# Reworked tail of the last batch's down projection: new order of the closing matmuls, and the final row tile finished, scaled, added and stored in two column halves

A Trainium2 kernel in raw Bass, reviewed for correctness before it was run.

## The reference

~~~python
import numpy as np
import jax
import jax.numpy as jnp
def _softmax(x, axis=-1):
    return jax.nn.softmax(x, axis=axis)
def _gelu(x):
    return jax.nn.gelu(x, approximate=True)
def _silu(x):
    return jax.nn.silu(x)
def _sigmoid(x):
    return jax.nn.sigmoid(x)
def _layernorm(x, axis=-1, eps=1e-05):
    m = jnp.mean(x, axis=axis, keepdims=True)
    v = jnp.var(x, axis=axis, keepdims=True)
    return (x - m) / jnp.sqrt(v + eps)
def _scatter_add(tgt, idx, src, axis=0):
    return tgt.at[idx].add(src)
def _segment_sum(src, seg, n):
    return jax.ops.segment_sum(src, seg, n)
kernel_name = 'mk_flamingo_gated_d1_seqx_r4_6e7309'
def setup_inputs(seed: int=0):
    np.random.seed(seed)
    _w = jnp.asarray
    def _rec_inputs():
        import jax
        import jax.numpy as jnp
        _rk = jax.random.key(seed)
        x = -0.0005207 + 1.001 * jax.random.normal(jax.random.fold_in(_rk, 1), (4, 512, 512), jnp.float32)
        _lenS = 512 - jax.random.randint(jax.random.fold_in(_rk, 7), (4,), 0, max(1, 512 // 4) + 1, jnp.int32)
        _lenS2 = 512 - jax.random.randint(jax.random.fold_in(_rk, 8), (4,), 0, max(1, 512 // 4) + 1, jnp.int32)
        _ctx_2048P = jax.random.normal(jax.random.fold_in(_rk, 12), (4, 16, 512), jnp.float32)
        _ctx_2048c = jax.random.dirichlet(jax.random.fold_in(_rk, 512), 0.3 * jnp.ones((16,), jnp.float32), (4, 512))
        _ctx_2048t = jnp.einsum('bsk,bkd->bsd', _ctx_2048c, _ctx_2048P)
        _ctx_2048t = _ctx_2048t * jax.lax.rsqrt(jnp.mean(jnp.square(_ctx_2048t)) + 1e-12) * 0.953939
        ctx_2048 = -5.72187e-05 + 0.999849 * (_ctx_2048t + 0.3 * jax.random.normal(jax.random.fold_in(_rk, 612), (4, 512, 512), jnp.float32))
        _validS = jnp.arange(512)[None, :] < _lenS[:, None]
        _validS2 = jnp.arange(512)[None, :] < _lenS2[:, None]
        _causal = jnp.tril(jnp.ones((512, 512), dtype=bool))
        mask_BxSx4224_bf0 = jnp.logical_not(jnp.ones((4, 512, 1056), dtype=bool))
        _g = jax.random.normal(jax.random.fold_in(_rk, 9001), (2, 1), jnp.float32)
        _g = jnp.sign(_g) * jnp.maximum(jnp.abs(_g), 1.0) + (_g == 0) * 1.0
        g_xattn = _g[0]
        g_ffn = _g[1]
        return (x, ctx_2048, mask_BxSx4224_bf0, g_xattn, g_ffn)
    x, ctx_2048, mask_BxSx4224_bf0, g_xattn, g_ffn = _rec_inputs()
    def _L0_xattn_setup():
        import jax, jax.numpy as jnp
        import numpy as np
        import math
        DIM = 512
        B, Q_LEN, KV_LEN = (8, 128, 1024)
        key = jax.random.key(seed)
        ks = jax.random.split(key, 8)
        x = jax.random.normal(ks[0], (B, Q_LEN, DIM), dtype=jnp.float32)
        mask = jnp.zeros((B, Q_LEN, KV_LEN + Q_LEN), dtype=bool)
        k_cache = jax.random.normal(ks[1], (B, KV_LEN, DIM), dtype=jnp.float32)
        v_cache = jax.random.normal(ks[2], (B, KV_LEN, DIM), dtype=jnp.float32)
        scale = 1.0 / math.sqrt(DIM)
        wq = jax.random.normal(ks[3], (DIM, DIM), dtype=jnp.float32) * scale
        wk = jax.random.normal(ks[4], (DIM, DIM), dtype=jnp.float32) * scale
        wv = jax.random.normal(ks[5], (DIM, DIM), dtype=jnp.float32) * scale
        wo = jax.random.normal(ks[6], (DIM, DIM), dtype=jnp.float32) * scale
        return {'x': x, 'mask': mask, 'k_cache': k_cache, 'v_cache': v_cache, 'wq': wq, 'wk': wk, 'wv': wv, 'wo': wo}
    _L0_xattn_all = _L0_xattn_setup()
    _L0_xattn_in = {k: v for k, v in _L0_xattn_all.items() if k in ('wq', 'wk', 'wv', 'wo')}
    del _L0_xattn_all
    def _L0_ffn_setup():
        import jax, jax.numpy as jnp
        import numpy as np
        @jax.custom_vjp
        def ste_sign(x):
            return jnp.sign(x)
        def _ste_fwd(x):
            return (jnp.sign(x), None)
        def _ste_bwd(_, g):
            return (g,)
        ste_sign.defvjp(_ste_fwd, _ste_bwd)
        D_MODEL = 512
        D_HIDDEN = 2048
        key = jax.random.key(seed)
        k_x, k_up, k_dn = jax.random.split(key, 3)
        x = jax.random.normal(k_x, (2, 512, D_MODEL), dtype=jnp.float32)
        up_weight = jax.random.normal(k_up, (D_HIDDEN, D_MODEL), dtype=jnp.float32) * 0.02
        down_weight = jax.random.normal(k_dn, (D_MODEL, D_HIDDEN), dtype=jnp.float32) * 0.02
        up_scale = jnp.ones((D_HIDDEN,), dtype=jnp.float32)
        down_scale = jnp.ones((D_MODEL,), dtype=jnp.float32)
        output_scale = jnp.ones((1,), dtype=jnp.float32)
        return {'x': x, 'up_weight': up_weight, 'down_weight': down_weight, 'up_scale': up_scale, 'down_scale': down_scale, 'output_scale': output_scale}
    _L0_ffn_all = _L0_ffn_setup()
    _L0_ffn_in = {k: v for k, v in _L0_ffn_all.items() if k in ('up_weight', 'down_weight', 'up_scale', 'down_scale', 'output_scale')}
    del _L0_ffn_all
    return {'x': x, 'ctx_2048': ctx_2048, 'mask_BxSx4224_bf0': mask_BxSx4224_bf0, 'g_xattn': g_xattn, 'g_ffn': g_ffn, 'L0_xattn_wq': _L0_xattn_in['wq'], 'L0_xattn_wk': _L0_xattn_in['wk'], 'L0_xattn_wv': _L0_xattn_in['wv'], 'L0_xattn_wo': _L0_xattn_in['wo'], 'L0_ffn_up_weight': _L0_ffn_in['up_weight'], 'L0_ffn_down_weight': _L0_ffn_in['down_weight'], 'L0_ffn_up_scale': _L0_ffn_in['up_scale'], 'L0_ffn_down_scale': _L0_ffn_in['down_scale'], 'L0_ffn_output_scale': _L0_ffn_in['output_scale']}
def reference(x, ctx_2048, mask_BxSx4224_bf0, g_xattn, g_ffn, L0_xattn_wq, L0_xattn_wk, L0_xattn_wv, L0_xattn_wo, L0_ffn_up_weight, L0_ffn_down_weight, L0_ffn_up_scale, L0_ffn_down_scale, L0_ffn_output_scale):
    import jax
    import jax.numpy as jnp
    def _L0_xattn_ref(x, mask, k_cache, v_cache, wq, wk, wv, wo):
        import jax, jax.numpy as jnp
        import numpy as np
        import math
        DIM = 512
        B, Q_LEN, KV_LEN = (8, 128, 1024)
        q = jnp.einsum('bsd,ed->bse', x, wq)
        k_new = jnp.einsum('bsd,ed->bse', x, wk)
        v_new = jnp.einsum('bsd,ed->bse', x, wv)
        k = jnp.concatenate([k_cache, k_new], axis=1)
        v = jnp.concatenate([v_cache, v_new], axis=1)
        scale = 1.0 / math.sqrt(q.shape[-1])
        scores = jnp.einsum('bqd,bkd->bqk', q, k) * scale
        attn = jax.nn.softmax(scores, axis=-1)
        out = jnp.einsum('bqk,bkd->bqd', attn, v)
        return jnp.einsum('bqd,ed->bqe', out, wo)
    def _L0_ffn_ref(x, up_weight, down_weight, up_scale, down_scale, output_scale):
        import jax, jax.numpy as jnp
        import numpy as np
        @jax.custom_vjp
        def ste_sign(x):
            return jnp.sign(x)
        def _ste_fwd(x):
            return (jnp.sign(x), None)
        def _ste_bwd(_, g):
            return (g,)
        ste_sign.defvjp(_ste_fwd, _ste_bwd)
        D_MODEL = 512
        D_HIDDEN = 2048
        up_w = ste_sign(up_weight)
        down_w = ste_sign(down_weight)
        hidden = jnp.einsum('bsd,hd->bsh', x, up_w) * up_scale
        hidden = jax.nn.relu(hidden)
        out = jnp.einsum('bsh,dh->bsd', hidden, down_w) * down_scale
        return out * output_scale
    x = x + jnp.tanh(g_xattn[0]) * _L0_xattn_ref(_layernorm(x, axis=-1), mask_BxSx4224_bf0, ctx_2048, ctx_2048, L0_xattn_wq, L0_xattn_wk, L0_xattn_wv, L0_xattn_wo)
    x = x + jnp.tanh(g_ffn[0]) * _L0_ffn_ref(_layernorm(x, axis=-1), L0_ffn_up_weight, L0_ffn_down_weight, L0_ffn_up_scale, L0_ffn_down_scale, L0_ffn_output_scale)
    return x
_drawn_inputs = setup_inputs
def setup_inputs(seed=0):
    import zlib
    import numpy as np
    out = dict(_drawn_inputs(seed))
    spreads = {'L0_ffn_up_scale': (1.0, 0.2), 'L0_ffn_down_scale': (1.0, 0.2)}
    factors = {}
    for name, (base, spread) in spreads.items():
        noise = np.random.default_rng([zlib.crc32(name.encode()), seed]).standard_normal(out[name].shape)
        drawn = base * np.exp(spread * noise) if base else spread * noise
        out[name] = jnp.asarray(drawn.astype(out[name].dtype))
    for name, factor in factors.items():
        out[name] = (out[name] * factor).astype(out[name].dtype)
    return out
~~~

## The kernel before

This version passed the check below.

~~~python
from contextlib import ExitStack
import concourse.bass as bass
from concourse import mybir
F32 = mybir.dt.float32
F32R = mybir.dt.float32r
ALU = mybir.AluOpType
ACT = mybir.ActivationFunctionType
AX = mybir.AxisListType
P = 128
HI, LO = 0, 1
PASSES = ((HI, HI), (HI, LO), (LO, HI))
def gated_block(nc, x, ctx_kv, ctx_turned, g_xattn, g_ffn, wk, wq, wv, wo, ffn_w, up_scale, down_scale,
                output_scale, out):
    BATCH, ROWS, DIM = x.shape
    HC = ffn_w.shape[0]
    RT = ROWS // P
    DC = DIM // P
    KEYS = ctx_kv.shape[1] + ROWS
    KC = KEYS // P
    EPS = 1e-5
    SCALE = float(DIM) ** -0.5
    assert RT == 4 and DC == 4 and KC == 8 and HC == 16 and BATCH == 4
    W_K, W_Q, W_V, W_O = range(4)
    TURNS_BATCH = 2 * RT + RT
    TURNS_ALL = RT + TURNS_BATCH * BATCH
    PROJS_FIRST = 2 * DC
    PROJS_BATCH = 4 * 4
    PROJS_ALL = PROJS_FIRST + PROJS_BATCH * (BATCH - 1) + 2 * 4
    SPLIT = {W_K: 0, W_Q: DC, W_O: 2 * DC, W_V: 3 * DC}
    def turn0(b):
        return RT + TURNS_BATCH * b
    def proj0(b):
        return PROJS_FIRST + PROJS_BATCH * b
    row_tiles = "(r p) d -> p r d"
    x_v = x.rearrange("b (r p) d -> b p r d", p=P)
    ctx_v = ctx_kv.rearrange("b (r p) d -> b p r d", p=P)
    ctx_turned_v = ctx_turned.rearrange("b (c p) k -> b p c k", p=P)
    out_v = out.rearrange("b (r p) d -> p (b r) d", p=P)
    with ExitStack() as stack:
        def sb(name, shape, dt=F32):
            return stack.enter_context(nc.sbuf_tensor(name, shape, dt))
        def pb(name, shape):
            return stack.enter_context(nc.psum_tensor(name, shape, F32))
        def sem(name):
            return stack.enter_context(nc.semaphore(name))
        rows = sb("rows", [P, BATCH * RT, DIM])
        weights = sb("weights", [P, 4, 2, DC, DIM], F32R)
        four_x = sb("four_x", [P, 4, 2, DC, ROWS], F32R)
        xT, qT = four_x[:, 0], four_x[:, 1]
        ctx_side = four_x[:, 2]
        new_side = four_x[:, 3]
        probsT = sb("probsT", [P, 2, KC, ROWS], F32R)
        probs = sb("probs", [P, 2, KEYS])
        raw_ctx = sb("raw_ctx", [P, RT, DIM])
        raw_w = sb("raw_w", [P, 2, DIM])
        normed = sb("normed", [P, RT, DIM])
        out_gain = sb("out_gain", [P, DIM])
        ident = sb("ident", [P, P])
        hid_gain = sb("hid_gain", [P, HC])
        stats = sb("stats", [P, RT, 6])
        mean_var = sb("mean_var", [P, RT, 2])
        var_eps = sb("var_eps", [P, RT])
        minus_half = sb("minus_half", [P, RT])
        eps = sb("eps", [P, RT])
        rstd = sb("rstd", [P, RT])
        neg_max = sb("neg_max", [P, RT])
        row_sum = sb("row_sum", [P, RT])
        row_inv = sb("row_inv", [P, RT])
        row_gain = sb("row_gain", [P, RT])
        gates_raw = sb("gates_raw", [P, 3])
        gates = sb("gates", [P, 2])
        ffn_gain = sb("ffn_gain", [P, 1])
        raw_of = {W_K: rows[:, RT:2 * RT, :], W_Q: rows[:, 2 * RT:3 * RT, :], W_V: rows[:, 3 * RT:4 * RT, :],
                  W_O: probs[:, :, :].rearrange("p s (k n) -> p (s k) n", n=DIM)}
        signs = weights[:, :, :, :, :].rearrange("p w s c n -> p (w s c n)").rearrange(
            "p (j k n) -> p j k n", j=HC, k=2)
        hid = probs[:, :, :].rearrange("p s (k n) -> p (s k) n", n=ROWS)
        scaled = raw_ctx
        HR = 4
        hid_split = probsT[:, :, :, :].rearrange("p s k n -> p (s k) n").rearrange(
            "p (k s) n -> p k s n", s=2)
        score = [pb(f"score{i}", [P, 2, 512]) for i in range(2)]
        proj = pb("proj", [P, 2, 512])
        turn = pb("turn", [P, 2, 512])
        def wide(r):
            return score[r // 2][:, r % 2, :]
        def turn_bank(n):
            return wide(n) if n < RT else turn[:, n % 2, :]
        small_in, ctx_in, out_stored = map(sem, ("small_in", "ctx_in", "out_stored"))
        x0_in = [sem(f"x0_in{i}") for i in range(RT)]
        x_in = {b: sem(f"x_in{b}") for b in range(1, BATCH)}
        wk_in = [sem(f"wk_in{i}") for i in range(DC)]
        w_in = {w: sem(f"w_in{w}") for w in (W_Q, W_V, W_O)}
        signs_in = sem("signs_in")
        ident_zero, ident_ready, half_ready = map(sem, ("ident_zero", "ident_ready", "half_ready"))
        tanh_done, gain_done = sem("tanh_done"), sem("gain_done")
        w_hi, w_ready = sem("w_hi"), sem("w_ready")
        turned, turn_hi, turn_lo = map(sem, ("turned", "turn_hi", "turn_lo"))
        proj_done, proj_hi, proj_lo = map(sem, ("proj_done", "proj_hi", "proj_lo"))
        scored, max_done, exp_done = map(sem, ("scored", "max_done", "exp_done"))
        ctx_hi, ctx_ready = sem("ctx_hi"), sem("ctx_ready")
        stats_done, meanvar_done, eps_done, rstd_done, normed_done = map(sem, (
            "stats_done", "meanvar_done", "eps_done", "rstd_done", "normed_done"))
        inv_done, rowgain_done = sem("inv_done"), sem("rowgain_done")
        wo_done, attended = sem("wo_done"), sem("attended")
        signs_ready = sem("signs_ready")
        up_done, relu_done, hid_hi, hid_ready = map(sem, ("up_done", "relu_done", "hid_hi", "hid_ready"))
        down_done, acc_out, acc_scaled, out_ready = map(sem, ("down_done", "acc_out", "acc_scaled", "out_ready"))
        odd_scaled, pool_scaled, pool_out_ready = map(sem, ("odd_scaled", "pool_scaled", "pool_out_ready"))
        last_scaled = sem("last_scaled")
        LAST = RT * (BATCH - 1)
        LAST_DOWNS = [(j, r) for r in (0, 1) for j in (HC - 3, HC - 2)] + [(HC - 1, 0), (HC - 1, 1)] + [
            (j, r) for r in (2, 3) for j in (HC - 3, HC - 2, HC - 1)]
        def last_down(r):
            return RT * (HC * BATCH - 3) + LAST_DOWNS.index((HC - 1, r)) + 1
        LAST_POOL, LAST_DVE = 1, (0, 2, 3)
        def turned_split(b):
            return 2 * b
        def values_split(b):
            return 2 * b + 1
        block = stack.enter_context(nc.Block())
        @block.sync
        def _(sp):
            def load_signs(j):
                if j >= 1:
                    sp.wait_ge(signs_ready, j)
                sp.dma_start(raw_w[:, :, :], ffn_w[j]).then_inc(signs_in, 16)
            sp.dma_start(rows[:, 0, :], x_v[0, :, 0, :]).then_inc(x0_in[0], 16)
            sp.dma_start(rows[:, 1, :], x_v[0, :, 1, :]).then_inc(x0_in[1], 16)
            sp.dma_start(rows[:, 2, :], x_v[0, :, 2, :]).then_inc(x0_in[2], 16)
            sp.dma_start(rows[:, 3, :], x_v[0, :, 3, :]).then_inc(x0_in[3], 16)
            for e in range(1, DC):
                sp.dma_start(raw_of[W_K][:, e, :], wk[:, e].rearrange("p c n -> p (c n)")).then_inc(wk_in[e], 16)
            sp.dma_start(raw_of[W_Q], wq.rearrange("p e c n -> p e (c n)")).then_inc(w_in[W_Q], 16)
            sp.dma_start(raw_ctx[:, :, :], ctx_turned_v[0]).then_inc(ctx_in, 16)
            sp.dma_start(raw_of[W_O], wo.rearrange(row_tiles, p=P)).then_inc(w_in[W_O], 16)
            sp.dma_start(raw_of[W_V], wv.rearrange(row_tiles, p=P)).then_inc(w_in[W_V], 16)
            for i, g in enumerate((g_xattn, g_ffn, output_scale)):
                sp.dma_start(gates_raw[:, i:i + 1], g.rearrange("(a n) -> a n", a=1).broadcast_to([P, 1])
                             ).then_inc(small_in, 16)
            sp.dma_start(out_gain[:, :], down_scale.rearrange("(a n) -> a n", a=1).broadcast_to([P, DIM])
                         ).then_inc(small_in, 16)
            sp.dma_start(hid_gain[:, :], up_scale).then_inc(small_in, 16)
            load_signs(0)
            sp.wait_ge(w_ready, SPLIT[W_K] + DC)
            sp.dma_start(rows[:, RT:2 * RT, :], x_v[1]).then_inc(x_in[1], 16)
            sp.wait_ge(w_ready, SPLIT[W_Q] + DC)
            sp.dma_start(rows[:, 2 * RT:3 * RT, :], x_v[2]).then_inc(x_in[2], 16)
            sp.wait_ge(ctx_ready, turned_split(0) + 1)
            sp.dma_start(raw_ctx[:, :, :], ctx_v[0]).then_inc(ctx_in, 16)
            sp.wait_ge(w_ready, SPLIT[W_V] + DC)
            sp.dma_start(rows[:, 3 * RT:4 * RT, :], x_v[3]).then_inc(x_in[3], 16)
            for b in range(1, BATCH):
                sp.wait_ge(ctx_ready, values_split(b - 1) + 1)
                sp.dma_start(raw_ctx[:, :, :], ctx_turned_v[b]).then_inc(ctx_in, 16)
                sp.wait_ge(ctx_ready, turned_split(b) + 1)
                sp.dma_start(raw_ctx[:, :, :], ctx_v[b]).then_inc(ctx_in, 16)
            for j in range(1, HC):
                load_signs(j)
            for t in range(BATCH * RT - RT):
                sp.wait_ge(out_ready, t + 1)
                sp.dma_start(out_v[:, t, :], rows[:, t, :]).then_inc(out_stored, 16)
            for r in (0, 2, LAST_POOL, 3):
                if r == LAST_POOL:
                    sp.wait_ge(pool_out_ready, 1)
                else:
                    sp.wait_ge(out_ready, RT * (BATCH - 1) + LAST_DVE.index(r) + 1)
                sp.dma_start(out_v[:, LAST + r, :], rows[:, LAST + r, :]).then_inc(out_stored, 16)
            sp.wait_ge(out_stored, 16 * BATCH * RT)
        @block.gpsimd
        def _(pool):
            pool.memset(ident[:, :], 0.0).then_inc(ident_zero, 1)
            pool.memset(minus_half[:, :], -0.5).then_inc(half_ready, 1)
            pool.memset(eps[:, :], EPS).then_inc(half_ready, 1)
            pool.wait_ge(ident_zero, 1)
            pool.affine_select(out=ident[:, :], in_=ident[:, :], compare_op=ALU.not_equal, fill=1.0, base=0,
                               pattern=[[-1, P]], channel_multiplier=1).then_inc(ident_ready, 1)
            pool.wait_ge(half_ready, 2)
            def inverse_std(n):
                pool.wait_ge(meanvar_done, RT * n + RT)
                pool.tensor_tensor(var_eps[:, :], mean_var[:, :, 1], eps[:, :], ALU.add).then_inc(eps_done, 1)
                pool.wait_ge(eps_done, n + 1)
                pool.tensor_tensor(rstd[:, :], var_eps[:, :], minus_half[:, :], ALU.pow).then_inc(rstd_done, 1)
            def weight_low(w, i):
                pool.wait_ge(w_hi, SPLIT[w] + i + 1)
                pool.tensor_tensor(weights[:, w, LO, i, :], raw_of[w][:, i, :], weights[:, w, HI, i, :].bitcast(F32),
                                   ALU.subtract).then_inc(w_ready, 1)
            def context_low(n):
                pool.wait_ge(ctx_hi, n + 1)
                pool.tensor_tensor(ctx_side[:, LO], raw_ctx[:, :, :], ctx_side[:, HI].bitcast(F32),
                                   ALU.subtract).then_inc(ctx_ready, 1)
            weight_low(W_K, 0)
            inverse_std(0)
            pool.wait_ge(normed_done, RT)
            for i in range(1, DC):
                weight_low(W_K, i)
            for i in range(DC):
                weight_low(W_Q, i)
            context_low(turned_split(0))
            for i in range(DC):
                weight_low(W_O, i)
            for i in range(DC):
                weight_low(W_V, i)
            for b in range(BATCH):
                inverse_std(b + 1)
                context_low(values_split(b))
                if b + 1 < BATCH:
                    context_low(turned_split(b + 1))
            for n in range(BATCH + 1, 2 * BATCH):
                inverse_std(n)
            pool.wait_ge(acc_out, 2 * (BATCH - 1) + 1)
            pool.tensor_tensor(scaled[:, LAST_POOL, :], scaled[:, LAST_POOL, :], out_gain[:, :], ALU.mult
                               ).then_inc(pool_scaled, 1)
            pool.wait_ge(pool_scaled, 1)
            pool.tensor_tensor(rows[:, LAST + LAST_POOL, :], rows[:, LAST + LAST_POOL, :], scaled[:, LAST_POOL, :],
                               ALU.add).then_inc(pool_out_ready, 1)
        @block.tensor
        def _(pe):
            def turn_job(n, tiles):
                if n >= RT:
                    pe.wait_ge(turn_lo, n - 1)
                bank = turn_bank(n)
                for k, tile in enumerate(tiles):
                    last = pe.transpose(bank[:, k * P:(k + 1) * P], tile, ident[:, :])
                last.then_inc(turned, 1)
            def cols(src):
                return [src[:, k * P:(k + 1) * P] for k in range(4)]
            def product(bank, lhs, rhs, start, stop):
                for i, (l, r) in enumerate(PASSES):
                    last = pe.matmul(bank, lhs(l), rhs(r), start=start and i == 0, stop=stop and i == 2)
                return last
            def proj_job(n, terms):
                if n >= 2:
                    pe.wait_ge(proj_lo, n - 1)
                for i, (lhs, rhs) in enumerate(terms):
                    last = product(proj[:, n % 2, :], lhs, rhs, i == 0, i == len(terms) - 1)
                last.then_inc(proj_done, 1)
            def out_of(buf, c, lo, hi):
                return lambda s: buf[:, s, c, lo:hi]
            def feature_major(w, e):
                return [(out_of(weights[:, w], e, c * P, (c + 1) * P), out_of(xT, c, 0, ROWS)) for c in range(DC)]
            def v_terms(r):
                return [(out_of(xT, c, r * P, (r + 1) * P), out_of(weights[:, W_V], c, 0, DIM)) for c in range(DC)]
            def attn_terms(e):
                new = [(out_of(new_side, r, e * P, (e + 1) * P), out_of(probsT, DC + r, 0, ROWS)) for r in range(RT)]
                old = [(out_of(ctx_side, r, e * P, (e + 1) * P), out_of(probsT, r, 0, ROWS)) for r in range(RT)]
                return new, old
            def scores(b, t):
                if t >= 2:
                    pe.wait_ge(exp_done, RT * b + t - 1)
                if t == 0:
                    pe.wait_ge(ctx_ready, turned_split(b) + 1)
                for half, side in enumerate((ctx_side, new_side)):
                    for c in range(DC):
                        if t == 0 and half == 0:
                            pe.wait_ge(proj_lo, proj0(b) - DC + c + 1)
                        last = product(score[t % 2][:, half, :], out_of(qT, c, t * P, (t + 1) * P),
                                       out_of(side, c, 0, ROWS), c == 0, c == DC - 1)
                last.then_inc(scored, 1)
            def turn_probs(b, t):
                pe.wait_ge(exp_done, RT * b + t + 1)
                for half in range(2):
                    turn_job(turn0(b) + 2 * t + half, cols(probs[:, t % 2, half * 512:(half + 1) * 512]))
            def turn_next_rows(b, r):
                pe.wait_ge(normed_done, RT * (b + 1) + r + 1)
                turn_job(turn0(b) + 2 * RT + r, cols(normed[:, r, :]))
            def batch(b):
                last_batch = b + 1 == BATCH
                for t in range(RT):
                    scores(b, t)
                    if t >= 1:
                        turn_probs(b, t - 1)
                n = proj0(b)
                if b == 0:
                    pe.wait_ge(w_ready, SPLIT[W_V] + DC)
                proj_job(n, v_terms(0))
                proj_job(n + 1, v_terms(1))
                turn_probs(b, RT - 1)
                proj_job(n + 2, v_terms(2))
                proj_job(n + 3, v_terms(3))
                pe.wait_ge(turn_lo, turn0(b) + 2 * RT)
                for e in range(DC):
                    new, old = attn_terms(e)
                    pe.wait_ge(proj_lo, n + 4 + e - 1)
                    for i, (lhs, rhs) in enumerate(new):
                        if e == 0:
                            pe.wait_ge(proj_lo, n + i + 1)
                        product(proj[:, e % 2, :], lhs, rhs, i == 0, False)
                    if e == 0:
                        pe.wait_ge(ctx_ready, values_split(b) + 1)
                    for i, (lhs, rhs) in enumerate(old):
                        last = product(proj[:, e % 2, :], lhs, rhs, False, i == RT - 1)
                    last.then_inc(proj_done, 1)
                    if e in (1, 2):
                        turn_next_rows(b, 2 * (e - 1))
                        turn_next_rows(b, 2 * (e - 1) + 1)
                for c in range(DC):
                    pe.wait_ge(proj_lo, n + 4 + c + 1)
                    for r in range(RT):
                        if c == 0 and r in (0, 2):
                            pe.wait_ge(exp_done, RT * b + RT)
                        last = product(wide(r), out_of(qT, c, r * P, (r + 1) * P),
                                       out_of(weights[:, W_O], c, 0, DIM), c == 0, c == DC - 1)
                        if c == DC - 1:
                            last.then_inc(wo_done, 1)
                if not last_batch:
                    pe.wait_ge(turn_lo, turn0(b) + 3 * RT)
                    for e in range(DC):
                        proj_job(n + 8 + e, feature_major(W_K, e))
                    for e in range(DC):
                        proj_job(n + 12 + e, feature_major(W_Q, e))
                    pe.wait_ge(attended, RT * (b + 1))
            pe.wait_ge(ident_ready, 1)
            for r in range(RT):
                pe.wait_ge(normed_done, r + 1)
                turn_job(r, cols(normed[:, r, :]))
            pe.wait_ge(turn_lo, RT)
            for m, w in enumerate((W_K, W_Q)):
                for e in range(DC):
                    pe.wait_ge(w_ready, SPLIT[w] + e + 1)
                    proj_job(DC * m + e, feature_major(w, e))
            for b in range(BATCH):
                batch(b)
            def up(c, j):
                g = HC * c + j
                if c == 0:
                    pe.wait_ge(signs_ready, j + 1)
                if g < 2:
                    pe.wait_ge(proj_lo, PROJS_ALL)
                else:
                    pe.wait_ge(relu_done, g - 1)
                for k in range(DC):
                    for s in (HI, LO):
                        last = pe.matmul(proj[:, j % 2, :], signs[:, j, 0, k * P:(k + 1) * P], four_x[:, c, s, k, :],
                                         start=(k == 0 and s == HI), stop=(k == DC - 1 and s == LO))
                last.then_inc(up_done, 1)
            def down(c, j, tiles=range(RT)):
                g = HC * c + j
                pe.wait_ge(hid_ready, g + 1)
                for r in tiles:
                    if j == 0 and c == 0:
                        pe.wait_ge(attended, RT * (BATCH - 1) + r + 1)
                    elif j == 0:
                        pe.wait_ge(acc_out if r % 2 else acc_scaled, 2 * (c - 1) + r // 2 + 1)
                    for s in (HI, LO):
                        last = pe.matmul(wide(r), hid_split[:, j % HR, s, r * P:(r + 1) * P], signs[:, j, 1, :],
                                         start=(j == 0 and s == HI), stop=(j == HC - 1 and s == LO))
                    last.then_inc(down_done, 1)
            def turn_next_block(c, r):
                pe.wait_ge(normed_done, RT * (BATCH + c + 1) + r + 1)
                turn_job(TURNS_ALL + RT * c + r, cols(normed[:, r, :]))
            for c in range(BATCH):
                pe.wait_ge(turn_lo, TURNS_ALL + RT * c)
                for j in range(HC):
                    up(c, j)
                    if j >= 2 and not (c == BATCH - 1 and j == HC - 1):
                        down(c, j - 2)
                    elif j < 2 and c > 0:
                        down(c - 1, HC - 2 + j)
                    if c < BATCH - 1 and 8 <= j < 12:
                        turn_next_block(c, j - 8)
            for j, r in LAST_DOWNS:
                down(BATCH - 1, j, tiles=[r])
        @block.scalar
        def _(act):
            def four(bank):
                return bank.rearrange("p (k n) -> p k n", n=P)
            def weight_high(w, i):
                if w == W_K:
                    act.wait_ge(wk_in[i], 16)
                elif i == 0:
                    act.wait_ge(w_in[w], 16)
                act.activation(weights[:, w, HI, i, :], raw_of[w][:, i, :], ACT.Copy).then_inc(w_hi, 1)
            def context_high(n):
                act.wait_ge(ctx_in, 16 * (n + 1))
                act.activation(ctx_side[:, HI], raw_ctx[:, :, :], ACT.Copy).then_inc(ctx_hi, 1)
            def turn_out(n, dst):
                act.wait_ge(turned, n + 1)
                act.activation(dst, four(turn_bank(n)), ACT.Copy).then_inc(turn_hi, 1)
            def proj_out(n, dst, scale=1.0):
                act.wait_ge(proj_done, n + 1)
                act.activation(dst, proj[:, n % 2, :], ACT.Copy, scale=scale).then_inc(proj_hi, 1)
            def exponentials(b, t):
                act.wait_ge(max_done, RT * b + t + 1)
                act.activation(probs[:, t % 2, :], score[t % 2][:, :, :].rearrange("p a n -> p (a n)"), ACT.Exp,
                               bias=neg_max[:, t:t + 1], accum_out=row_sum[:, t:t + 1]).then_inc(exp_done, 1)
            def probs_out(b, t):
                for half in range(2):
                    turn_out(turn0(b) + 2 * t + half, probsT[:, HI, 4 * half:4 * half + 4, t * P:(t + 1) * P])
            def take_signs(j):
                act.wait_ge(signs_in, 16 * (j + 1))
                act.activation(signs[:, j], raw_w[:, :, :], ACT.Sign).then_inc(signs_ready, 1)
            def rows_out(n, r, dst):
                turn_out(n, dst[:, HI, :, r * P:(r + 1) * P])
            def batch(b):
                last_batch = b + 1 == BATCH
                n, m = turn0(b), proj0(b)
                if b == 0:
                    act.wait_ge(w_ready, SPLIT[W_O] + DC)
                for t in range(RT):
                    exponentials(b, t)
                    if t >= 1:
                        probs_out(b, t - 1)
                    if last_batch:
                        take_signs(t)
                context_high(values_split(b))
                proj_out(m, new_side[:, HI, 0, :])
                proj_out(m + 1, new_side[:, HI, 1, :])
                probs_out(b, RT - 1)
                if last_batch:
                    take_signs(4)
                proj_out(m + 2, new_side[:, HI, 2, :])
                proj_out(m + 3, new_side[:, HI, 3, :])
                if last_batch:
                    take_signs(5)
                for e in range(DC):
                    proj_out(m + 4 + e, qT[:, HI, e, :])
                    if e in (1, 2):
                        for r in (2 * e - 2, 2 * e - 1):
                            rows_out(n + 2 * RT + r, r, xT)
                    if last_batch:
                        take_signs(6 + e)
                if last_batch:
                    take_signs(10)
                    take_signs(11)
                    act.wait_ge(wo_done, RT * BATCH)
                    return
                context_high(turned_split(b + 1))
                for e in range(DC):
                    proj_out(m + 8 + e, new_side[:, HI, e, :])
                for e in range(DC):
                    proj_out(m + 12 + e, qT[:, HI, e, :], SCALE)
            def first_k(e):
                proj_out(e, new_side[:, HI, e, :])
            def first_q(e):
                proj_out(DC + e, qT[:, HI, e, :], SCALE)
            act.dma_start(raw_of[W_K][:, 0, :], wk[:, 0].rearrange("p c n -> p (c n)")).then_inc(wk_in[0], 16)
            weight_high(W_K, 0)
            weight_high(W_K, 1)
            for r in range(RT):
                rows_out(r, r, xT)
            weight_high(W_K, 2)
            weight_high(W_K, 3)
            first_k(0)
            weight_high(W_Q, 0)
            weight_high(W_Q, 1)
            first_k(1)
            weight_high(W_Q, 2)
            weight_high(W_Q, 3)
            first_k(2)
            context_high(turned_split(0))
            first_k(3)
            weight_high(W_O, 0)
            weight_high(W_O, 1)
            first_q(0)
            weight_high(W_O, 2)
            weight_high(W_O, 3)
            first_q(1)
            weight_high(W_V, 0)
            weight_high(W_V, 1)
            first_q(2)
            weight_high(W_V, 2)
            weight_high(W_V, 3)
            first_q(3)
            act.wait_ge(small_in, 16 * 5)
            act.activation(gates[:, :], gates_raw[:, 0:2], ACT.Tanh).then_inc(tanh_done, 1)
            for b in range(BATCH):
                batch(b)
            def relu(c, j):
                g = HC * c + j
                if g >= HR:
                    act.wait_ge(hid_ready, g - HR + 1)
                act.wait_ge(up_done, g + 1)
                act.activation(hid[:, j % HR, :], proj[:, j % 2, :], ACT.Relu,
                               scale=hid_gain[:, j:j + 1]).then_inc(relu_done, 1)
            def accumulator_out(c, r):
                act.wait_ge(down_done, RT * (HC * c + HC - 1) + r + 1)
                act.activation(scaled[:, r, :], wide(r), ACT.Copy).then_inc(acc_out, 1)
            for c in range(BATCH):
                for j in range(HC):
                    relu(c, j)
                    if c == 0 and j < 4:
                        take_signs(12 + j)
                    if c > 0 and j == 1:
                        accumulator_out(c - 1, 1)
                        accumulator_out(c - 1, 3)
                    if c < BATCH - 1 and 8 <= j < 12:
                        rows_out(TURNS_ALL + RT * c + j - 8, j - 8, four_x[:, c + 1])
            act.wait_ge(down_done, last_down(LAST_POOL))
            act.activation(scaled[:, LAST_POOL, :], wide(LAST_POOL), ACT.Copy).then_inc(acc_out, 1)
        @block.vector
        def _(dve):
            def four(bank):
                return bank.rearrange("p (k n) -> p k n", n=P)
            def turn_out(n, dst):
                dve.wait_ge(turn_hi, n + 1)
                dve.tensor_tensor(dst(LO), four(turn_bank(n)), dst(HI).bitcast(F32), ALU.subtract
                                  ).then_inc(turn_lo, 1)
            def proj_out(n, dst, scale=None):
                dve.wait_ge(proj_hi, n + 1)
                if scale is None:
                    dve.tensor_tensor(dst(LO), proj[:, n % 2, :], dst(HI).bitcast(F32), ALU.subtract
                                      ).then_inc(proj_lo, 1)
                else:
                    dve.scalar_tensor_tensor(dst(LO), proj[:, n % 2, :], scale, dst(HI).bitcast(F32),
                                             ALU.mult, ALU.subtract).then_inc(proj_lo, 1)
            def chunk(buf, c):
                return lambda s: buf[:, s, c, :]
            def part(buf, r):
                return lambda s: buf[:, s, :, r * P:(r + 1) * P]
            def maxima(b, t):
                dve.wait_ge(scored, RT * b + t + 1)
                dve.reduce_max(neg_max[:, t:t + 1], score[t % 2][:, :, :].rearrange("p a n -> p (a n)"),
                               AX.X, negate=True).then_inc(max_done, 1)
            def probs_out(b, t):
                for half in range(2):
                    turn_out(turn0(b) + 2 * t + half,
                             lambda s, half=half: probsT[:, s, 4 * half:4 * half + 4, t * P:(t + 1) * P])
            def norm_stats(tile0):
                for r in range(RT):
                    dve.bn_stats(stats[:, r, :], rows[:, tile0 + r, :]).then_inc(stats_done, 1)
            def norm_moments(n):
                dve.wait_ge(stats_done, RT * n + RT)
                for r in range(RT):
                    dve.bn_aggr(mean_var[:, r, :], stats[:, r, :]).then_inc(meanvar_done, 1)
            def norm_rows(n, tile0):
                dve.wait_ge(rstd_done, n + 1)
                for r in range(RT):
                    dve.tensor_scalar(normed[:, r, :], rows[:, tile0 + r, :], mean_var[:, r, 0:1], rstd[:, r:r + 1],
                                      ALU.subtract, ALU.mult).then_inc(normed_done, 1)
            def batch(b):
                last_batch = b + 1 == BATCH
                next_tile0 = 0 if last_batch else RT * (b + 1)
                n, m = turn0(b), proj0(b)
                maxima(b, 0)
                maxima(b, 1)
                probs_out(b, 0)
                if not last_batch:
                    dve.wait_ge(x_in[b + 1], 16)
                norm_stats(next_tile0)
                maxima(b, 2)
                norm_moments(b + 1)
                probs_out(b, 1)
                norm_rows(b + 1, next_tile0)
                maxima(b, 3)
                probs_out(b, 2)
                proj_out(m, chunk(new_side, 0))
                proj_out(m + 1, chunk(new_side, 1))
                probs_out(b, 3)
                proj_out(m + 2, chunk(new_side, 2))
                proj_out(m + 3, chunk(new_side, 3))
                dve.wait_ge(exp_done, RT * b + RT)
                dve.reciprocal(row_inv[:, :], row_sum[:, :]).then_inc(inv_done, 1)
                dve.wait_ge(inv_done, b + 1)
                dve.tensor_scalar(row_gain[:, :], row_inv[:, :], gates[:, 0:1], None, ALU.mult
                                  ).then_inc(rowgain_done, 1)
                for e in range(DC):
                    proj_out(m + 4 + e, chunk(qT, e))
                    if e in (1, 2):
                        for r in (2 * e - 2, 2 * e - 1):
                            turn_out(n + 2 * RT + r, part(xT, r))
                dve.wait_ge(rowgain_done, b + 1)
                for r in range(RT):
                    dve.wait_ge(wo_done, RT * b + r + 1)
                    mine = rows[:, RT * b + r, :]
                    dve.scalar_tensor_tensor(mine, wide(r), row_gain[:, r:r + 1], mine, ALU.mult, ALU.add
                                             ).then_inc(attended, 1)
                if last_batch:
                    return
                for e in range(DC):
                    proj_out(m + 8 + e, chunk(new_side, e))
                for e in range(DC):
                    proj_out(m + 12 + e, chunk(qT, e), SCALE)
            for r in range(RT):
                dve.wait_ge(x0_in[r], 16)
                dve.bn_stats(stats[:, r, :], rows[:, r, :]).then_inc(stats_done, 1)
            norm_moments(0)
            norm_rows(0, 0)
            for r in range(RT):
                turn_out(r, part(xT, r))
            for e in range(DC):
                proj_out(e, chunk(new_side, e))
            for e in range(DC):
                proj_out(DC + e, chunk(qT, e), SCALE)
            dve.wait_ge(tanh_done, 1)
            dve.tensor_tensor(ffn_gain[:, :], gates[:, 1:2], gates_raw[:, 2:3], ALU.mult).then_inc(gain_done, 1)
            dve.wait_ge(gain_done, 1)
            dve.tensor_scalar(out_gain[:, :], out_gain[:, :], ffn_gain[:, 0:1], None, ALU.mult
                              ).then_inc(gain_done, 1)
            for b in range(BATCH):
                batch(b)
            def split_hidden(c, j):
                g = HC * c + j
                slot = hid_split[:, j % HR]
                dve.wait_ge(relu_done, g + 1)
                if g >= HR:
                    dve.wait_ge(down_done, RT * (g - HR + 1))
                dve.tensor_copy(slot[:, HI, :], hid[:, j % HR, :]).then_inc(hid_hi, 1)
                dve.wait_ge(hid_hi, g + 1)
                dve.tensor_tensor(slot[:, LO, :], hid[:, j % HR, :], slot[:, HI, :].bitcast(F32), ALU.subtract
                                  ).then_inc(hid_ready, 1)
            def scale_even(c, r):
                dve.wait_ge(down_done, RT * (HC * c + HC - 1) + r + 1)
                dve.tensor_tensor(scaled[:, r, :], wide(r), out_gain[:, :], ALU.mult).then_inc(acc_scaled, 1)
            def scale_odd(c, r):
                dve.wait_ge(acc_out, 2 * c + r // 2 + 1)
                dve.tensor_tensor(scaled[:, r, :], scaled[:, r, :], out_gain[:, :], ALU.mult).then_inc(odd_scaled, 1)
            def add_rows(c, r, scaled_sem):
                dve.wait_ge(scaled_sem, 2 * c + r // 2 + 1)
                mine = rows[:, RT * c + r, :]
                dve.tensor_tensor(mine, mine, scaled[:, r, :], ALU.add).then_inc(out_ready, 1)
            for c in range(BATCH):
                for j in range(HC):
                    if c < BATCH - 1 and j == 5:
                        norm_moments(BATCH + c + 1)
                    split_hidden(c, j)
                    if c > 0 and j == 1:
                        scale_even(c - 1, 0)
                        scale_even(c - 1, 2)
                    if c > 0 and j == 2:
                        add_rows(c - 1, 0, acc_scaled)
                        scale_odd(c - 1, 1)
                        add_rows(c - 1, 1, odd_scaled)
                    if c > 0 and j == 3:
                        add_rows(c - 1, 2, acc_scaled)
                        scale_odd(c - 1, 3)
                        add_rows(c - 1, 3, odd_scaled)
                    if c < BATCH - 1 and j == 4:
                        norm_stats(RT * c + RT)
                    if c < BATCH - 1 and j == 6:
                        norm_rows(BATCH + c + 1, RT * c + RT)
                    if c < BATCH - 1 and 8 <= j < 12:
                        turn_out(TURNS_ALL + RT * c + j - 8, part(four_x[:, c + 1], j - 8))
            for r in LAST_DVE:
                dve.wait_ge(down_done, last_down(r))
                dve.tensor_tensor(scaled[:, r, :], wide(r), out_gain[:, :], ALU.mult).then_inc(last_scaled, 1)
                dve.wait_ge(last_scaled, LAST_DVE.index(r) + 1)
                mine = rows[:, LAST + r, :]
                dve.tensor_tensor(mine, mine, scaled[:, r, :], ALU.add).then_inc(out_ready, 1)
def laid_out(inputs):
    import numpy as _np
    p = 128
    def given(name):
        return _np.ascontiguousarray(inputs[name])
    def by_columns(w):
        d = w.shape[0] // p
        return _np.ascontiguousarray(w.reshape(d, p, d, p).transpose(3, 0, 2, 1))
    up, down = given('L0_ffn_up_weight'), given('L0_ffn_down_weight')
    hc, dc = up.shape[0] // p, up.shape[1] // p
    up_laid = up.reshape(hc, p, dc, p).transpose(0, 3, 2, 1).reshape(hc, p, 1, dc * p)
    down_laid = down.T.reshape(hc, p, 1, down.shape[0])
    return {
        'x': given('x'),
        'ctx': given('ctx_2048'),
        'ctx_turned': _np.ascontiguousarray(given('ctx_2048').transpose(0, 2, 1)),
        'g_xattn': given('g_xattn'),
        'g_ffn': given('g_ffn'),
        'wk': by_columns(given('L0_xattn_wk')),
        'wq': by_columns(given('L0_xattn_wq')),
        'wv': _np.ascontiguousarray(given('L0_xattn_wv').T),
        'wo': _np.ascontiguousarray(given('L0_xattn_wo').T),
        'ffn_w': _np.ascontiguousarray(_np.concatenate([up_laid, down_laid], axis=2)),
        'up_scale': _np.ascontiguousarray(given('L0_ffn_up_scale').reshape(hc, p).T),
        'down_scale': given('L0_ffn_down_scale'),
        'output_scale': given('L0_ffn_output_scale'),
    }
def kernel(**inputs):
    from concourse import bacc as _bacc
    from concourse import mybir as _mybir
    from concourse.bass_utils import run_bass_kernel_spmd as _run
    nc = _bacc.Bacc("TRN2", target_bir_lowering=False, num_devices=1, dynamic_dma_scratch_size=256)
    arrays, args = {}, []
    for name, a in laid_out(inputs).items():
        arrays[f"in_{name}"] = a
        args.append(nc.dram_tensor(f"in_{name}", a.shape, _mybir.dt.from_np(a.dtype), kind="ExternalInput").ap())
    shape = inputs['x'].shape
    args.append(nc.dram_tensor("result", tuple(shape), _mybir.dt.float32, kind="ExternalOutput").ap())
    gated_block(nc, *args)
    r = _run(nc, [arrays], core_ids=[0])
    return r.results[0]["result"]
~~~

## The change

The change shortens the end of the kernel, where the last row tile must be accumulated, scaled, added to the residual and stored one after another. The closing down-projection matmuls of row tiles 0, 1 and 2 are reordered. The final three hidden chunks of row tile 3 are issued as two 256-column halves, each with its own `down_done` increment. The Vector engine can then scale and add the first half, and its store can start, while TensorE is still working on the second half.

~~~diff
--- before.py
+++ after.py
@@ -108,13 +108,16 @@
         down_done, acc_out, acc_scaled, out_ready = map(sem, ("down_done", "acc_out", "acc_scaled", "out_ready"))
         odd_scaled, pool_scaled, pool_out_ready = map(sem, ("odd_scaled", "pool_scaled", "pool_out_ready"))
         last_scaled = sem("last_scaled")
         LAST = RT * (BATCH - 1)
-        LAST_DOWNS = [(j, r) for r in (0, 1) for j in (HC - 3, HC - 2)] + [(HC - 1, 0), (HC - 1, 1)] + [
-            (j, r) for r in (2, 3) for j in (HC - 3, HC - 2, HC - 1)]
+        LAST_DOWNS = [(HC - 3, 0), (HC - 2, 0), (HC - 3, 1), (HC - 2, 1), (HC - 3, 2), (HC - 1, 0), (HC - 1, 1),
+                      (HC - 2, 2), (HC - 1, 2)]
+        LAST_HALVES = [slice(0, DIM // 2), slice(DIM // 2, DIM)]
         def last_down(r):
             return RT * (HC * BATCH - 3) + LAST_DOWNS.index((HC - 1, r)) + 1
-        LAST_POOL, LAST_DVE = 1, (0, 2, 3)
+        def last_half(h):
+            return RT * (HC * BATCH - 3) + len(LAST_DOWNS) + h + 1
+        LAST_POOL, LAST_DVE = 1, (0, 2)
         def turned_split(b):
             return 2 * b
         def values_split(b):
             return 2 * b + 1
@@ -159,15 +162,18 @@
                 load_signs(j)
             for t in range(BATCH * RT - RT):
                 sp.wait_ge(out_ready, t + 1)
                 sp.dma_start(out_v[:, t, :], rows[:, t, :]).then_inc(out_stored, 16)
-            for r in (0, 2, LAST_POOL, 3):
+            for r in (0, 2, LAST_POOL):
                 if r == LAST_POOL:
                     sp.wait_ge(pool_out_ready, 1)
                 else:
                     sp.wait_ge(out_ready, RT * (BATCH - 1) + LAST_DVE.index(r) + 1)
                 sp.dma_start(out_v[:, LAST + r, :], rows[:, LAST + r, :]).then_inc(out_stored, 16)
-            sp.wait_ge(out_stored, 16 * BATCH * RT)
+            for h, cut in enumerate(LAST_HALVES):
+                sp.wait_ge(out_ready, RT * (BATCH - 1) + len(LAST_DVE) + h + 1)
+                sp.dma_start(out_v[:, LAST + RT - 1, cut], rows[:, LAST + RT - 1, cut]).then_inc(out_stored, 16)
+            sp.wait_ge(out_stored, 16 * (BATCH * RT + 1))
         @block.gpsimd
         def _(pool):
             pool.memset(ident[:, :], 0.0).then_inc(ident_zero, 1)
             pool.memset(minus_half[:, :], -0.5).then_inc(half_ready, 1)
@@ -360,8 +366,14 @@
                     if c < BATCH - 1 and 8 <= j < 12:
                         turn_next_block(c, j - 8)
             for j, r in LAST_DOWNS:
                 down(BATCH - 1, j, tiles=[r])
+            for h, cut in enumerate(LAST_HALVES):
+                for j in (HC - 3, HC - 2, HC - 1):
+                    for s in (HI, LO):
+                        last = pe.matmul(wide(RT - 1)[:, cut], hid_split[:, j % HR, s, (RT - 1) * P:RT * P],
+                                         signs[:, j, 1, cut], start=False, stop=(h == 1 and j == HC - 1 and s == LO))
+                last.then_inc(down_done, 1)
         @block.scalar
         def _(act):
             def four(bank):
                 return bank.rearrange("p (k n) -> p k n", n=P)
@@ -636,8 +648,15 @@
                 dve.tensor_tensor(scaled[:, r, :], wide(r), out_gain[:, :], ALU.mult).then_inc(last_scaled, 1)
                 dve.wait_ge(last_scaled, LAST_DVE.index(r) + 1)
                 mine = rows[:, LAST + r, :]
                 dve.tensor_tensor(mine, mine, scaled[:, r, :], ALU.add).then_inc(out_ready, 1)
+            for h, cut in enumerate(LAST_HALVES):
+                dve.wait_ge(down_done, last_half(h))
+                dve.tensor_tensor(scaled[:, RT - 1, cut], wide(RT - 1)[:, cut], out_gain[:, cut], ALU.mult
+                                  ).then_inc(last_scaled, 1)
+                dve.wait_ge(last_scaled, len(LAST_DVE) + h + 1)
+                mine = rows[:, LAST + RT - 1, cut]
+                dve.tensor_tensor(mine, mine, scaled[:, RT - 1, cut], ALU.add).then_inc(out_ready, 1)
 def laid_out(inputs):
     import numpy as _np
     p = 128
     def given(name):
~~~

## The check

The check is the build for the chip, then a run in the instruction-level simulator with its race detector on. The run must end, and the outputs must be finite and agree with the reference within bounds. The ways it can end:

A. it passes
B. a data race: two accesses to the same memory (SBUF, PSUM or DRAM) that nothing orders, a PSUM bank conflict among them
C. a semaphore race: a wait that different increments can meet, or an increment or clear that is not ordered with a wait and can change what the wait sees
D. deadlock or hang: instructions wait on each other for ever, whether the build finds the cycle, the simulator stops, or the run times out
E. NaN or inf turns up in an output or on the way
F. wrong values: finite, but they differ from the reference by more than the check allows
G. a read of memory that was never written or still holds another tile's data, or an access out of bounds
H. the build refuses the kernel: no space, an operand or instruction that the hardware rules do not allow, or a check of the builder such as low-precision accumulation
I. the chip stops the program with an error

## The review, before the run

**1. The PSUM bank of row tile 3 (least trusted).**
- `wide(RT - 1)` is `score[1][:, 1, :]`: 512 fp32 values per partition, which is exactly one 2 KiB bank. Both entries of `LAST_HALVES` lie in that bank, on all 128 partitions.
- TensorE writes columns 0:256 with six matmuls and raises `down_done`. With no wait it goes on to six matmuls into columns 256:512.
- The Vector engine passes `dve.wait_ge(down_done, last_half(0))` after the first six and reads `wide(RT - 1)[:, cut]` with `cut` = 0:256.
- Nothing orders this read against the second six matmuls. TensorE never waits on `last_scaled`, and the Vector engine waits for `last_half(1)` only afterwards.
- The bytes are disjoint, but bank and quadrants are the same. The Trainium skill's "PSUM — Partial Sum Buffer" says a TensorE write and a VectorE access to one bank and quadrant collide even at disjoint columns, and that semaphores must guard by bank.
- The earlier version kept to whole banks throughout. Examples are `turn_lo` before a turn bank is rewritten, `proj_lo` or `relu_done` for `proj`, and `exp_done` or `attended` for the score banks. In its tail, tile 3 was read only after `last_down(3)`. This is the first place where one bank has a reader and a writer that are free to overlap.
- Timing may hide the overlap. The Vector engine first handles tile 2, two 512-element fp32 instructions of roughly 0.65 µs each. TensorE may be through most of the second half by then. That is not an order, and a detector that follows semaphores would still report the pair.

**2. Accumulation flags.**
- The bank was opened at `j == 0` with `start` over all 512 columns. The halves use `start=False`, so each adds to its own columns.
- `stop` is set only on the last matmul of the second half, so the first half is read inside an open group. The hardware allows a synchronised partial read. A simulator check on open groups is a small risk.

**3. `down_done` counts.**
- The main loop gives every tile of all chunks except 13, 14 and 15 of batch 3: 4·(64−3) = 244.
- `LAST_DOWNS` has nine entries. Each of tiles 0, 1 and 2 gets j = 13, 14, 15 in that order.
- `last_down(0)` = 250, `last_down(1)` = 251, `last_down(2)` = 253. `last_half` gives 254 and 255. All are reached, and by TensorE alone.
- The largest `split_hidden` wait is 4·60 = 240, below the reordered part.

**4. `hid_split` slots.** Chunks 13, 14 and 15 sit in slots 1, 2 and 3, and no later chunk overwrites them. The half loop has no `hid_ready` wait, but the preceding `down` for (15, 2) already waited for 64 on the same engine.

**5. `last_scaled` and `out_ready`.** Tiles 0 and 2 give `last_scaled` 1 and 2, and the halves give 3 and 4, matching `len(LAST_DVE) + h + 1`. `out_ready` goes from 12 to 13, 14, 15 and 16, matching the store waits. Only the Vector engine increments either one.

**6. Pool path.** Three earlier batches give `acc_out` = 6 and the final ScalarE copy gives 7, which is what Pool waits for. Tile 1 is safe: its bank is finished at 251.

**7. Stores.** There are 12 + 3 + 2 = 17 stores, and the final wait is 16·17 = 272. The first half's DMA reads `rows` columns 0:256 while the Vector engine writes 256:512, which are disjoint SBUF bytes. Each `out_v` slice is stored once.

**8. SBUF reuse.** `scaled[:, 3]` was last used by batch 2's `scale_odd` and `add_rows` on the same engine, which has since waited on later `hid_hi` increments of its own. The halves then wait on `last_scaled` before reading what they wrote.

**9. Shapes and numerics.** `signs[:, j, 1, cut]` is [128, 256] and the stationary slice is [128, 128]. Each output column receives the same products in the same chunk order as before.

All counts close. The open suspicion is the unordered pair in one PSUM bank.

Chances: A 25%, B 65%, C 1%, D 1%, E 1%, F 2%, G 2%, H 2%, I 1%.

Forecast: B

## The result

The version failed with a data race.

~~~text
PsumBankConflict: PSUM bank conflict (core 0): DVE READ(score1) and the earlier PE WRITE(score1) both use PSUM bank 3, partitions 0-31, and nothing orders them: the earlier instruction is PE instruction #2822 and engine DVE is only synchronized with PE instructions through #2816. Two engines may not access one 2048-byte PSUM bank within the same 32-partition quadrant at the same time, reads included and whether or not their bytes overlap (here partitions 0-127 on PE and 0-127 on DVE): the bank is one single-ported RAM per partition and the hardware does not arbitrate. On trn2 the NEFF runs to completion and NRT reports TRAINIUM_NC_ERROR_TYPE_PSUM_COLLISION (NRT_EXEC_COMPLETED_WITH_ERR, code 1004), a colliding read can return corrupted data and a colliding Activation or DVE write is mostly dropped; measured for every pairing of a PE write, an Activation read or write and a DVE read or write in one block, clean across quadrants and across banks. Order the two with a semaphore wait, or put them on different banks. (neuron-cc's scheduler fences such pairs, in a pass concourse does not run; Tile serializes the accesses to each PSUM bank.)
Prior Instruction I-3505 :  PE Matmult out=[dt.float32@score1_set+768:[[1024, 128], [1, 256]]] in=[dt.float32r@weights_set+16128:[[16384, 128], [1, 256]], dt.float32r@probsT_set+3968:[[8192, 128], [1, 128]]] start_tensor_calc=False stop_tensor_calc=True tile_size=(128, 128) tile_position=(0, 0)  update:S[down_done]++1
Current Instruction I-4912 : DVE TensorTensor wait:S[down_done]>=254 out=[dt.float32@raw_ctx_set+1536:[[2048, 128], [1, 256]]] in=[dt.float32@score1_set+512:[[1024, 128], [1, 256]], dt.float32@out_gain_set:[[512, 128], [1, 256]]] op=AluOpType.mult  update:S[last_scaled]++1
~~~

## The repair

A later version passed the same check. Against the failing version:

~~~diff
--- before.py
+++ after.py
@@ -109,14 +109,11 @@
         odd_scaled, pool_scaled, pool_out_ready = map(sem, ("odd_scaled", "pool_scaled", "pool_out_ready"))
         last_scaled = sem("last_scaled")
         LAST = RT * (BATCH - 1)
-        LAST_DOWNS = [(HC - 3, 0), (HC - 2, 0), (HC - 3, 1), (HC - 2, 1), (HC - 3, 2), (HC - 1, 0), (HC - 1, 1),
-                      (HC - 2, 2), (HC - 1, 2)]
-        LAST_HALVES = [slice(0, DIM // 2), slice(DIM // 2, DIM)]
+        LAST_DOWNS = [(j, r) for r in (0, 1, 2) for j in (HC - 3, HC - 2)] + [(HC - 1, 0), (HC - 1, 1), (HC - 1, 2)] + [
+            (j, 3) for j in (HC - 3, HC - 2, HC - 1)]
         def last_down(r):
             return RT * (HC * BATCH - 3) + LAST_DOWNS.index((HC - 1, r)) + 1
-        def last_half(h):
-            return RT * (HC * BATCH - 3) + len(LAST_DOWNS) + h + 1
-        LAST_POOL, LAST_DVE = 1, (0, 2)
+        LAST_POOL, LAST_DVE = 1, (0, 2, 3)
         def turned_split(b):
             return 2 * b
         def values_split(b):
@@ -163,16 +160,13 @@
             for t in range(BATCH * RT - RT):
                 sp.wait_ge(out_ready, t + 1)
                 sp.dma_start(out_v[:, t, :], rows[:, t, :]).then_inc(out_stored, 16)
-            for r in (0, 2, LAST_POOL):
+            for r in (0, 2, LAST_POOL, 3):
                 if r == LAST_POOL:
                     sp.wait_ge(pool_out_ready, 1)
                 else:
                     sp.wait_ge(out_ready, RT * (BATCH - 1) + LAST_DVE.index(r) + 1)
                 sp.dma_start(out_v[:, LAST + r, :], rows[:, LAST + r, :]).then_inc(out_stored, 16)
-            for h, cut in enumerate(LAST_HALVES):
-                sp.wait_ge(out_ready, RT * (BATCH - 1) + len(LAST_DVE) + h + 1)
-                sp.dma_start(out_v[:, LAST + RT - 1, cut], rows[:, LAST + RT - 1, cut]).then_inc(out_stored, 16)
-            sp.wait_ge(out_stored, 16 * (BATCH * RT + 1))
+            sp.wait_ge(out_stored, 16 * BATCH * RT)
         @block.gpsimd
         def _(pool):
             pool.memset(ident[:, :], 0.0).then_inc(ident_zero, 1)
@@ -367,12 +361,6 @@
                         turn_next_block(c, j - 8)
             for j, r in LAST_DOWNS:
                 down(BATCH - 1, j, tiles=[r])
-            for h, cut in enumerate(LAST_HALVES):
-                for j in (HC - 3, HC - 2, HC - 1):
-                    for s in (HI, LO):
-                        last = pe.matmul(wide(RT - 1)[:, cut], hid_split[:, j % HR, s, (RT - 1) * P:RT * P],
-                                         signs[:, j, 1, cut], start=False, stop=(h == 1 and j == HC - 1 and s == LO))
-                last.then_inc(down_done, 1)
         @block.scalar
         def _(act):
             def four(bank):
@@ -649,13 +637,6 @@
                 dve.wait_ge(last_scaled, LAST_DVE.index(r) + 1)
                 mine = rows[:, LAST + r, :]
                 dve.tensor_tensor(mine, mine, scaled[:, r, :], ALU.add).then_inc(out_ready, 1)
-            for h, cut in enumerate(LAST_HALVES):
-                dve.wait_ge(down_done, last_half(h))
-                dve.tensor_tensor(scaled[:, RT - 1, cut], wide(RT - 1)[:, cut], out_gain[:, cut], ALU.mult
-                                  ).then_inc(last_scaled, 1)
-                dve.wait_ge(last_scaled, len(LAST_DVE) + h + 1)
-                mine = rows[:, LAST + RT - 1, cut]
-                dve.tensor_tensor(mine, mine, scaled[:, RT - 1, cut], ALU.add).then_inc(out_ready, 1)
 def laid_out(inputs):
     import numpy as _np
     p = 128
~~~

## Which parts matter

Each of these was run through the same check:

- only the part of the repair at lines 166 to 166 (from `for r in (0, 2, LAST_POOL):`) of the failing version: was refused by the build ("ValueError: tuple.index(x): x not in tuple /   line 697, in kernel: gated_block(nc, *args) /   line 125, in gated_block: @block.sync")
- only the part of the repair at lines 172 to 175 (from `for h, cut in enumerate(LAST_HALVES):`) of the failing version: failed with a data race, as before
- only the part of the repair at lines 370 to 375 (from `for h, cut in enumerate(LAST_HALVES):`) of the failing version: deadlocked ("DeadlockException: Deadlock detected! / simulate(): machine quiescent with 9 timeline(s) still parked — deadlock: /   core 0 I-150: parked on SemWait { wait: SyncWait { sync_type: semaphore, id: 153, ant_name: Some("out_ready"), wait_mode: sem_ge_imm, wait_value: Some(15), wait_reg: None }, receive_overhead_ns: 0 }")
- only the part of the repair at lines 652 to 658 (from `for h, cut in enumerate(LAST_HALVES):`) of the failing version: deadlocked ("DeadlockException: Deadlock detected! / simulate(): machine quiescent with 5 timeline(s) still parked — deadlock: /   core 0 I-150: parked on SemWait { wait: SyncWait { sync_type: semaphore, id: 153, ant_name: Some("out_ready"), wait_mode: sem_ge_imm, wait_value: Some(15), wait_reg: None }, receive_overhead_ns: 0 }")
- the repair without its part at lines 112 to 119 (from `LAST_DOWNS = [(HC - 3, 0), (HC - 2, 0), (HC - 3, 1), (HC - 2, 1), (HC `) of the failing version: was refused by the build ("ValueError: tuple.index(x): x not in tuple /   line 681, in kernel: gated_block(nc, *args) /   line 125, in gated_block: @block.sync")
- the repair without its part at lines 166 to 166 (from `for r in (0, 2, LAST_POOL):`) of the failing version: deadlocked ("DeadlockException: Deadlock detected! / simulate(): machine quiescent with 5 timeline(s) still parked — deadlock: /   core 0 I-4908: parked on SemWait { wait: SyncWait { sync_type: semaphore, id: 102, ant_name: Some("out_stored"), wait_mode: sem_ge_imm, wait_value: Some(256), wait_reg: None }, receive_overhead_ns: 0 }")

## Why

**The fault.** The new TensorE loop writes both halves of row tile 3 into `wide(RT - 1)`. That is `score[1][:, 1, :]`, 512 fp32 values per partition, one 2 KiB bank. After the six matmuls of the first half, `last.then_inc(down_done, 1)` raises the count and TensorE continues into columns 256:512 with no wait. The Vector engine's `dve.wait_ge(down_done, last_half(h))` with h = 0 asks for 244 + 9 + 0 + 1 = 254. It then reads columns 0:256 of the same bank. Nothing orders that read against the second six matmuls.

**The message matches.**
- The Vector instruction waits for `down_done` >= 254 and reads score1 from element 512, 256 wide. That is the first half.
- The TensorE instruction writes score1 from element 768, 256 wide, with `stop_tensor_calc=True` and a `down_done` update. In that loop only the last matmul of the second half sets `stop`.
- TensorE is at #2822 and the Vector engine is synchronised through #2816. The gap of six is the second half: three chunks times HI and LO.

The bytes are disjoint, but bank 3 and the partitions are shared, and the checker's rule is per bank and 32-partition quadrant. In the simulator the TensorE write came earlier. The report rests on the missing order and does not show that the two coincided in time.

**What the repair does.** It removes the three half loops (SP's, TensorE's and the Vector engine's) and puts (13, 3), (14, 3) and (15, 3) at the end of `LAST_DOWNS`. `LAST_DVE` becomes (0, 2, 3). `last_down(3)` is now 244 + 12 = 256, raised by TensorE's final write to bank 3. In the tail the Vector engine reads the bank only after that. This is a real order, so the fault is cured and not silenced. The price is the overlap inside tile 3 that the change was made for.

**What the runs of parts show.** The race lies between the TensorE loop (lines 370 to 375) and the Vector loop (lines 652 to 658). Neither can go alone.
- Without the TensorE loop, `down_done` ends at 253. In code order, SP's first half store waits for `out_ready` 4·3 + 2 + 0 + 1 = 15. The Vector engine's add, later in the file, would raise it to 15 but sits behind its wait for 254. SP waits for the Vector engine, and the Vector engine for an increment that no longer exists.
- Without the Vector loop, SP waits for the same 15, while the remaining Vector code stops at 14.

These deadlocks come from counts and say nothing about the bank.

The other parts put tile 3 back into `LAST_DOWNS` and `LAST_DVE` and match the stores to that.
- Lines 172 to 175 alone leave the race as before.
- Line 166 alone is refused, because `LAST_DVE.index(3)` finds no 3 in (0, 2). The repair without lines 112 to 119 is refused by the same lookup.
- The repair without line 166 makes 12 + 3 = 15 stores, 240 in `out_stored`, against a wait for 256.

The entries of tiles 0, 1 and 2 in `LAST_DOWNS` are also reordered. The order before the change and the repaired order both passed, and the message involves only bank 3, so nothing points to that reordering.

**A smaller change, not run.** Both Vector halves could wait for `last_half(1)` = 255. TensorE's last write to the bank would then precede both reads and the split stores would stay, but the overlap with TensorE would be lost.

**Not settled.** No run isolates the two loops together without the rest of the repair. Whether a read inside the open accumulation group would be accepted once ordered is not shown.

## On a chip

Yes, if the two accesses meet in time: by the Trainium skill's "PSUM — Partial Sum Buffer" and the tool message, the run then ends with status 1004, and the Vector engine's read of the partial sums can return wrong data, even at disjoint columns. Whether they would meet on a given run is not shown; the code only leaves it to timing, with the Vector engine first busy finishing tile 2.

## The review in hindsight

The review named the fault and the letter. The deciding step was to place both column halves in one bank and then ask what holds TensorE back after the first `down_done`: "TensorE never waits on `last_scaled`, and the Vector engine waits for `last_half(1)` only afterwards." It judged the pair by bank and quadrant rather than by bytes, and it did not accept probable timing as an order. The message confirms its values: 254 for the first half's wait, and six unsynchronised matmuls behind it.

Its count for `out_ready` agrees with the 15 in two of the deadlock messages. No message shows its 272 for `out_stored`; the 256 in the third deadlock is the repair's wait. The concern about reading inside an open group was kept as a small risk. The result neither confirms nor refutes it, since the simulator reported the read after the group's last matmul.

## What to carry to other kernels

When a change splits a PSUM tile by columns so that one engine can read the first part while TensorE fills the next, check whether both parts lie in one 2 KiB bank and the same 32-partition quadrants; disjoint bytes do not help. Look for a semaphore that orders the reader against the writes still to come, and not only against the writes whose result it reads. If that order would remove the overlap, the parts need different banks or different 32-partition quadrants, or the split gives no overlap with TensorE there. Where a tail like this one is taken apart, recount every wait that depends on it, because removing one side alone turned the race into a deadlock.
